# A change to a kernel

A Trainium2 kernel in Tile for eight cores. Each change is traced through the code before it is run; then its result is given, and at the end why.

## The inputs

From the reference program:

~~~python
kernel_name = 'mk_vit_tower_postln_d1_tok_img1024_r4_8a078d'
~~~

The reference program's inputs, by name, type and shape, before any split over the cores:

~~~text
x: bfloat16 [16, 3, 96, 96]
L0_tok_W: bfloat16 [768, 256]
L0_attn_ln1_g: bfloat16 [256]
L0_attn_ln1_b: bfloat16 [256]
L0_attn_Wqkv: bfloat16 [256, 768]
L0_attn_bqkv: bfloat16 [768]
L0_attn_Wo: bfloat16 [256, 256]
L0_attn_bo: bfloat16 [256]
L0_attn_ln2_g: bfloat16 [256]
L0_attn_ln2_b: bfloat16 [256]
L0_attn_W1: bfloat16 [256, 1024]
L0_attn_b1: bfloat16 [1024]
L0_attn_W2: bfloat16 [1024, 256]
L0_attn_b2: bfloat16 [256]
L0_ffn_W1: bfloat16 [8, 256, 1024]
L0_ffn_b1: bfloat16 [8, 1024]
L0_ffn_W2: bfloat16 [8, 1024, 256]
L0_ffn_b2: bfloat16 [8, 256]
L0_ffn_Wr: bfloat16 [256, 8]
L0_ffn_br: bfloat16 [8]
~~~

## The kernel

This version passes the check below.

~~~python
import numpy as np
import ml_dtypes
from concourse import bass, mybir
from concourse.libnrt import PhysicalAddress, get_dma_mask_from_physical, logical_to_physical_core_id
from concourse.masks import make_identity
BF = mybir.dt.bfloat16
F32 = mybir.dt.float32
U32 = mybir.dt.uint32
ACT = mybir.ActivationFunctionType
ALU = mybir.AluOpType
AX = mybir.AxisListType
EPS = 1e-5
GRP = [list(range(8))]
_PHYS = [logical_to_physical_core_id(lg, 0, trn_type="TRN2") for lg in range(128)]
PARTNER = {_PHYS[lg]: _PHYS[lg ^ 1] for lg in range(128)}
NEG = -1e30
def input_shard_spec():
    return {"x": (("core_a", "core_b", "hbm"), None, None, None)}
CL = {}
def _consts():
    parts = []
    off = 0
    def add(name, a):
        nonlocal off
        full = np.zeros((128, a.shape[1]), np.float32)
        full[: a.shape[0]] = a
        CL[name] = (off, a.shape[1])
        off += a.shape[1]
        parts.append(full)
    t = np.arange(72)
    n = t % 36
    b = t // 36
    p = np.arange(128)
    d = p % 16
    inv = 1.0 / 10000.0 ** (np.arange(0, 16, 2, dtype=np.float64) / 16)
    ang = n[None, :] * inv[d % 8][:, None]
    add("cos", np.cos(ang))
    add("sin", np.sin(ang) * np.where(d < 8, -1.0, 1.0)[:, None])
    k36 = np.arange(36)
    add("mS", np.where(k36[None, :] <= n[:, None], 0.0, NEG))
    add("mT", np.where((b[:, None] == b[None, :]) & (n[:, None] <= n[None, :]), 0.0, NEG))
    ip = np.zeros((72, 128))
    ip[t, b * 64 + n] = 1
    add("ip", ip)
    add("bs", p[:, None] // 64 == np.arange(2)[None, :])
    CL["wide"] = off
    add("hm", np.repeat(p[:, None] // 16 % 4 == np.arange(4)[None, :], 144, axis=1))
    d36 = np.zeros((128, 36))
    for bb in range(2):
        d36[bb * 64 + k36, k36] = -1
    add("d36", np.repeat(d36, 8, axis=1))
    CL["split"] = off
    add("io8", np.tile(np.arange(8), (128, 1)))
    add("one", np.ones((128, 1)))
    sl = np.arange(256)
    add("ers", np.tile((sl % 32) * 8 + sl // 32, (128, 1)))
    add("e40", np.tile((32 + np.arange(40)) * 8, (128, 1)))
    add("u8", (t[:, None] < t[None, :]) * 8.0)
    CL["blk"] = off
    add("blk0", (np.arange(4)[:, None] == np.arange(128)[None, :] // 32) * 1.0)
    CL["perm"] = off
    for hb in range(2):
        add(f"perm{hb}", np.tile(np.arange(8) ^ (4 * hb), (128, 1)))
    return np.concatenate(parts, axis=1).astype(ml_dtypes.bfloat16)
def kernel(tc, ins, outs):
    nc = tc.nc
    V, G, A, T, SY = nc.vector, nc.gpsimd, nc.scalar, nc.tensor, nc.sync
    out = outs[0]
    cdat = _consts()
    cdram = nc.inline_tensor(cdat, name="cst")
    from contextlib import ExitStack
    ET = mybir.EngineType
    with ExitStack() as es:
        es.enter_context(tc.manual_schedule(engines={ET.PE, ET.Activation, ET.DVE}))
        wp = es.enter_context(tc.tile_pool(name="wp", bufs=1))
        xr = wp.tile([96, 6, 96], BF, name="xr")
        for q_ in range(6):
            (SY, A, G)[q_ % 3].dma_start(out=xr[q_ * 16 : q_ * 16 + 16], in_=ins["x"][q_ // 3, q_ % 3].rearrange("(g p) w -> p g w", p=16))
        oall = [wp.tile([72, 4, 256], BF, name=f"oall{i}") for i in range(2)]
        zt = wp.tile([128, 512], BF, name="zt")
        V.memset(zt[:], 0.0)
        for i in range(2):
            V.memset(oall[i][:], 0.0)
        yd = wp.tile([128, 2, 2, 128], BF, name="yd")
        zrecv = wp.tile([128, 256], BF, name="zrecv")
        cc = es.enter_context(
            tc.collective(replica_groups=GRP, shared_outs=[oall[0][:], oall[1][:], yd[:], zrecv[:]], sems=4)
        )
        s1, s2, s3, s4 = cc.sems
        def to_partner(dst, src, sem):
            n_eng = 0
            for arm in tc.SwitchCoreId([ET.Pool], n=128):
                phys = PARTNER[arm.pa.phys]
                pa = PhysicalAddress.from_phys(phys)
                mask = get_dma_mask_from_physical(arm.pa.phys, phys)
                n_eng = bin(mask).count("1")
                cc.remote_dma(dst, src, remote_sem=sem, pid=pa.pnc, routing_id=pa.rid, dma_engine_mask=mask)
            cc.wait_inc(sem, n_eng, acquire=[dst])
        wt = wp.tile([96, 8, 256], BF, name="wt")
        idt = wp.tile([128, 128], BF, name="idt")
        make_identity(nc, idt[:])
        cst = wp.tile([128, CL["blk"]], BF, name="cst_sb")
        blk = wp.tile([128, 128], BF, name="blk")
        perm = wp.tile([72, 8], BF, name="perm")
        G.memset(blk[:], 0.0)
        wq = wp.tile([128, 2, 768], BF, name="wq")
        wo = wp.tile([128, 2, 256], BF, name="wo")
        w1 = wp.tile([128, 2, 1024], BF, name="w1")
        w2 = wp.tile([128, 8, 256], BF, name="w2")
        e1 = wp.tile([128, 8, 1024], BF, name="e1")
        e2 = wp.tile([128, 4, 8, 256], BF, name="e2")
        f1 = wp.tile([128, 2, 1024], BF, name="f1")
        f2 = wp.tile([128, 8, 256], BF, name="f2")
        b1t = wp.tile([128, 4, 128], BF, name="b1t")
        b2t = wp.tile([128, 256], BF, name="b2t")
        fb1 = wp.tile([8, 128], BF, name="fb1")
        fb2 = wp.tile([1, 256], BF, name="fb2")
        G.memset(b1t[:], 0.0)
        G.memset(b2t[:], 0.0)
        wr = wp.tile([128, 2, 8], BF, name="wr")
        rwa_ = wp.tile([128, 640], F32, name="rwa")
        rwb_ = wp.tile([128, 128], F32, name="rwb")
        rwc_ = wp.tile([128, 512], F32, name="rwc")
        V.memset(rwa_[:], 0.0)
        G.memset(rwb_[:], 0.0)
        G.memset(rwc_[:], 0.0)
        rwa, rwb, rwc = rwa_[:].bitcast(BF), rwb_[:].bitcast(BF), rwc_[:].bitcast(BF)
        RA = {"L0_attn_bqkv": 0, "L0_attn_ln1_g": 1, "L0_attn_ln1_b": 2, "L0_attn_ln2_g": 3, "L0_attn_ln2_b": 4}
        RB = {"L0_attn_bo": 0, "L0_attn_b2": 4}
        RC = {"L0_attn_b1": 3, "L0_ffn_br": 7}
        def C(nm, p=128):
            if nm == "I":
                return idt[0:p, :]
            o, w = CL[nm]
            return cst[0:p, o : o + w]
        def sel(i, n):
            return C("I")[:, i : i + 1].to_broadcast([128, n])
        def ld(eng, dst, src):
            eng.dma_start(out=dst, in_=src)
        def lr(eng, rw, i, key):
            src = ins[key]
            n = src.shape[-1]
            ld(eng, rw[i : i + 1, 0:n], src[0:1, :] if len(src.shape) == 2 else src[:].unsqueeze(0))
        sp = es.enter_context(tc.tile_pool(name="sp", bufs=1))
        ebase = sp.tile([72, 8], F32, name="ebase")
        epst = sp.tile([72, 1], F32, name="epst")
        G.memset(epst[:], EPS)
        G.memset(ebase[:], float(np.e))
        v17 = sp.tile([72, 16, 17], BF, name="v17")
        G.memset(v17[:], 1.0)
        qbf = sp.tile([128, 640], BF, name="qbf")
        G.memset(qbf[:, 576:640], 0.0)
        split = CL["split"]
        A.preload_act_table_set("natural_log_exp_and_others")
        ld(SY, wt[:], ins["L0_tok_W"].rearrange("(i q) h -> q i h", q=96))
        ld(SY, wq[:], ins["L0_attn_Wqkv"].rearrange("(k p) n -> p k n", p=128))
        def rows(*ks):
            for k_ in ks:
                lr(SY, *((rwb, RB[k_]) if k_ in RB else (rwc, RC[k_])), k_)
        pid = SY.partition_id()
        half = pid % 2
        for k_ in ("L0_attn_ln1_g", "L0_attn_ln1_b", "L0_attn_ln2_g", "L0_attn_ln2_b"):
            lr(SY, rwa, RA[k_], k_)
        ld(SY, cst[:, 0 : CL["wide"]], cdram[:, 0 : CL["wide"]])
        lr(SY, rwa, 0, "L0_attn_bqkv")
        ld(SY, cst[:, CL["wide"] : split], cdram[:, CL["wide"] : split])
        ld(SY, w1[:], ins["L0_attn_W1"].rearrange("(k p) n -> p k n", p=128))
        ld(SY, wo[:], ins["L0_attn_Wo"].rearrange("(k p) n -> p k n", p=128))
        def ew1(j):
            ld(SY, e1[:, 2 * j : 2 * j + 2, :], ins["L0_ffn_W1"][bass.ds(half * 4 + j, 1)].rearrange("e (k p) n -> p (e k) n", p=128))
        ld(SY, w2[:], ins["L0_attn_W2"].rearrange("(k p) n -> p k n", p=128))
        rows("L0_attn_bo", "L0_attn_b2")
        ew1(0)
        rows("L0_attn_b1", "L0_ffn_br")
        ew1(1)
        ld(SY, wr[:], ins["L0_ffn_Wr"].rearrange("(k p) n -> p k n", p=128))
        ld(SY, cst[0:72, split:], cdram[0:72, split : CL["blk"]])
        ew1(2)
        ld(SY, perm[:], cdram[0:72, bass.ds(half * 8 + CL["perm"], 8)])
        ld(SY, blk[0:4], cdram[0:4, CL["blk"] : CL["perm"]])
        ew1(3)
        ld(SY, b1t[0:8], ins["L0_ffn_b1"][bass.ds(half * 4, 4)].rearrange("e (f p) -> f e p", p=128))
        ld(SY, b2t[0:4], ins["L0_ffn_b2"][bass.ds(half * 4, 4), :])
        for j in range(4):
            ld(SY, e2[:, j], ins["L0_ffn_W2"][bass.ds(half * 4 + j, 1)].rearrange("e (f p) n -> p (e f) n", p=128))
        wsw = wp.tile([128, 2, 512], BF, name="wsw")
        sv = wq[:, :, 0:512].rearrange("p k (h x e) -> p k h x e", x=2, e=8)
        dv = wsw[:].rearrange("p k (h x e) -> p k h x e", x=2, e=8)
        for k in range(2):
            for x in range(2):
                G.tensor_copy(out=dv[:, k, :, x, :], in_=sv[:, k, :, 1 - x, :])
        bsv = rwa[0:1, 0:512].rearrange("p (h x e) -> p h x e", x=2, e=8)
        bdv = rwa[0:1, 768:1280].rearrange("p (h x e) -> p h x e", x=2, e=8)
        for x in range(2):
            G.tensor_copy(out=bdv[:, :, x, :], in_=bsv[:, :, 1 - x, :])
        hm_ = cst[:, CL["hm"][0] : CL["hm"][0] + 576].rearrange("p (j t) -> p j t", j=4)
        hf32 = sp.tile([128, 1], F32, name="hf32")
        G.tensor_copy(out=hf32[:], in_=hm_[:, 3, 0:1])
        d36x = cst[:, CL["d36"][0] : CL["d36"][0] + 288].rearrange("p (k h) -> p k h", h=8)
        ph1 = es.enter_context(ExitStack())
        px = ph1.enter_context(tc.psum_pool(name="px", bufs=1))
        ph2 = ExitStack()
        XX = px.tile([128, 1536], F32, name="XX")
        X1, X3 = XX[0:72, 320:576], XX[0:72, 832:1088]
        BA, BB, BC = (XX[:, i * 512 : i * 512 + 512] for i in range(3))
        CUT = 192
        jt = [BC[:, 64:512], True]
        def warm(*ns):
            ns = [min(n, jt[0].shape[-1]) for n in ns]
            return [T.matmul(jt[0][:, 0:n], zt[:, 0:128], zt[:, 0:n], start=jt[1], stop=True, skip_group_check=True) for n in ns]
        pools = [ph2.enter_context(tc.psum_pool(name="pp", bufs=5))]
        def ps(nm, shape, dt=F32):
            return pools[0].tile(shape, dt, name=nm, tag="ps")
        def loose(ws, rs):
            for w in ws:
                for r_ in rs:
                    tc.declare_no_dep(w.ins, r_.ins, reason="other PSUM banks")
        def lstats(i, xin, cut):
            st = sp.tile([72, 2, 6], F32, name=f"st{i}")
            return st, V.bn_stats(out=st[:, 0], in_=xin[:, 0:cut])
        def lnorm(i, xin, o, st, cut, table=None):
            mv = sp.tile([72, 2], F32, name=f"mv{i}")
            ve = sp.tile([72, 1], F32, name=f"ve{i}")
            rs = sp.tile([72, 1], F32, name=f"rs{i}")
            xc = sp.tile([72, 256], BF, name=f"xc{i}")
            if st is None:
                st = sp.tile([72, 1, 6], F32, name=f"st{i}")
            i1 = V.bn_stats(out=st[:, st.shape[1] - 1], in_=xin[:, cut:256])
            V.bn_aggr(out=mv[:], in_=st[:].rearrange("p a b -> p (a b)"))
            A.activation(out=ve[:], in_=mv[:, 1:2], func=ACT.Ln, bias=epst[:])
            A.activation(out=rs[:], in_=ve[:], func=ACT.Exp, scale=-0.5)
            if table:
                A.preload_act_table_set(table)
            i2 = V.tensor_scalar(out=xc[:], in0=xin, scalar1=mv[:, 0:1], scalar2=None, op0=ALU.subtract)
            V.tensor_scalar(out=o, in0=xc[:], scalar1=rs[:], scalar2=None, op0=ALU.mult)
            return [i1, i2]
        def transpose2(pt, src):
            for k in range(2):
                T.transpose(pt[k], src[:, k * 128 : k * 128 + 128], C("I", 72)[:, 0:72])
            return pt
        warm(*[512] * 8)
        xp = sp.tile([96, 16, 36], BF, name="xp")
        xsrc = xr[:].rearrange("p g (x w) -> p w g x", w=16)
        xdst = xp[:].rearrange("p w (g x) -> p w g x", g=6)
        V.tensor_copy(out=xdst[:, 0:9], in_=xsrc[:, 0:9])
        A.activation(out=xdst[:, 9:16], in_=xsrc[:, 9:16], func=ACT.Copy)
        xpf = xp[:].rearrange("p w s -> p (w s)")
        S = [sp.tile([96, 4, 72], BF, name=f"S{hf}") for hf in range(2)]
        for hf in range(2):
            pt = ps(f"ptx{hf}", [96, 288])
            for j in range(3):
                c0 = j * 192 + hf * 96
                T.matmul(pt[:].rearrange("p (r j) -> p j r", j=3)[:, j], xpf[:, c0 : c0 + 96], C("I", 96)[:, 0:96], start=(j == 0), stop=(j == 2), skip_group_check=True)
            src = pt[:].rearrange("p (n i) -> p i n", i=4)
            if hf == 0:
                V.tensor_copy(out=S[hf][:], in_=src)
            else:
                A.activation(out=S[hf][:], in_=src, func=ACT.Copy)
        warm(512)
        jt[1] = False
        head, tail = (0, CUT), (CUT, 256)
        def acc(dst, lhs, rhs, parts=(head, tail), start=False, stop=False):
            return [T.matmul(dst[:, a:b], lhs, rhs[:, a:b], start=start, stop=stop, skip_group_check=True) for a, b in parts]
        def embed(dst, part, start=False, ks=(0, 2, 4, 6, 1, 3, 5, 7)):
            res = []
            for i in ks:
                res += acc(dst, S[i % 2][:, i // 2, :], wt[:, i, :], (part,), start=(start and i == 0))
            return res
        embed(X1, head, True)
        st1, rd = lstats(1, X1, CUT)
        loose(embed(X1, tail, True), [rd])
        cp1 = ps("cp1", [128, 8])
        cols1 = sp.tile([128, 8], F32, name="cols1")
        bcol = sp.tile([128, 2], BF, name="bcol")
        w1s = wp.tile([128, 2, 1024], BF, name="w1s")
        n1 = sp.tile([72, 256], BF, name="n1")
        rds = [rd] + lnorm(1, X1, n1[:], st1, CUT)
        loose(embed(X3, tail, True) + embed(X3, tail) + warm(448), rds)
        for i in range(2):
            for k in range(2):
                T.matmul(cp1[:, 2 * i + k : 2 * i + k + 1], rwa[:, k * 128 : k * 128 + 128], sel(i + 1, 1), start=True, stop=True)
                T.matmul(cp1[:, 4 + 2 * i + k : 5 + 2 * i + k], rwa[:, k * 128 : k * 128 + 128], sel(i + 3, 1), start=True, stop=True)
        embed(X3, head, ks=(0, 2, 4, 6, 1))
        qk = ps("qk", [128, 4, 72])
        sw = ps("sw", [128, 4, 72])
        pt1 = transpose2([ps(f"pt1{k}", [128, 72], BF)[:] for k in range(2)], n1)
        for dst, o in ((qk, 0), (sw, 768)):
            for c in range(4):
                T.matmul(dst[:, c], rwa[:, o + c * 128 : o + c * 128 + 128], sel(0, 72), start=(c == 0), stop=False, skip_group_check=True)
        V.tensor_copy(out=cols1[:], in_=cp1[:])
        G.tensor_copy(out=bcol[:], in_=cols1[:, 6:8])
        for k in range(2):
            G.tensor_scalar(out=w1s[:, k], in0=w1[:, k], scalar1=cols1[:, 4 + k : 5 + k], scalar2=None, op0=ALU.mult)
        nT = sp.tile([128, 2, 72], BF, name="nT")
        V.tensor_scalar(out=nT[:, 0], in0=pt1[0], scalar1=cols1[:, 0:1], scalar2=cols1[:, 2:3], op0=ALU.mult, op1=ALU.add)
        A.activation(out=nT[:, 1], in_=pt1[1], func=ACT.Identity, scale=cols1[:, 1:2], bias=cols1[:, 3:4])
        for dst, w in ((qk, wq), (sw, wsw)):
            for k in range(2):
                for c in range(4):
                    T.matmul(dst[:, c], w[:, k, c * 128 : c * 128 + 128], nT[:, k], start=False, stop=(k == 1), skip_group_check=True)
        vps = ps("vps", [72, 256])
        T.matmul(vps[:], sel(0, 72), rwa[:, 512:768], start=True, stop=False)
        for k in range(2):
            T.matmul(vps[:], nT[:, k], wq[:, k, 512:768], start=False, stop=(k == 1))
        t1 = sp.tile([128, 4, 72], BF, name="t1")
        t2 = sp.tile([128, 4, 72], BF, name="t2")
        r = sp.tile([128, 4, 72], BF, name="r")
        cosb = C("cos").unsqueeze(1).to_broadcast([128, 4, 72])
        sinb = C("sin").unsqueeze(1).to_broadcast([128, 4, 72])
        V.tensor_tensor(out=t1[:], in0=qk[:], in1=cosb, op=ALU.mult)
        V.tensor_tensor(out=t2[:], in0=sw[:], in1=sinb, op=ALU.mult)
        V.tensor_tensor(out=r[:], in0=t1[:], in1=t2[:], op=ALU.add)
        A.activation(out=v17[:, :, 0:16], in_=vps[:].rearrange("p (h d) -> p h d", d=16), func=ACT.Copy)
        V.tensor_tensor(out=qbf[:, 0:432].rearrange("p (j t) -> p j t", j=3),
                        in0=r[:, 0:2].rearrange("p c t -> p (c t)").unsqueeze(1).to_broadcast([128, 3, 144]), in1=hm_[:, 0:3], op=ALU.mult)
        A.activation(out=qbf[:, 432:576], in_=r[:, 0:2].rearrange("p c t -> p (c t)"), func=ACT.Copy, scale=hf32[:])
        qb = qbf[:, 0:576].rearrange("p (j c b q) -> p c b j q", j=4, c=2, b=2)
        m = sp.tile([128, 16], BF, name="m")
        md = sp.tile([128, 2, 36, 8], BF, name="md")
        scs = []
        for c in range(2):
            sc = ps(f"sc{c}", [128, 8, 36])
            scs.append(sc)
            T.matmul(sc[:], C("ip", 72), C("mS", 72).unsqueeze(1).to_broadcast([72, 8, 36]), start=True, stop=False,
                     skip_group_check=True)
        sTs = [ps(f"sT{g}", [72, 2, 4, 36]) for g in range(4)]
        def sT_mask(g):
            T.matmul(sTs[g][:], C("I", 72)[:, 0:72], C("mT", 72).rearrange("p (b q) -> p b q", b=2).unsqueeze(2).to_broadcast([72, 2, 4, 36]),
                     start=True, stop=False, skip_group_check=True)
        def sT_main(g):
            p0 = g % 2 * 64
            T.matmul(sTs[g][:], r[p0 : p0 + 64, 2 + g // 2, :], qb[p0 : p0 + 64, g // 2], start=False, stop=False, skip_group_check=True)
        for g in range(3):
            sT_mask(g)
        embed(X3, head, ks=(0, 2, 4, 6))
        for u in range(2):
            sc = scs[u]
            for j in range(4):
                for c in range(2):
                    for b in range(2):
                        q0 = j * 144 + c * 72 + b * 36
                        T.matmul(sc[b * 64 : b * 64 + 64, c * 4 + j, :], qbf[u * 64 : u * 64 + 64, q0 : q0 + 64],
                                 r[u * 64 : u * 64 + 64, 2 + c, b * 36 : b * 36 + 36], start=False, stop=True, skip_group_check=True)
        for u in range(2):
            V.tensor_reduce(out=m[:, u * 8 : u * 8 + 8], in_=scs[u][:], axis=AX.X, op=ALU.max)
            V.tensor_tensor(out=md[:, u], in0=d36x, in1=m[:, u * 8 : u * 8 + 8].unsqueeze(1).to_broadcast([128, 36, 8]), op=ALU.mult)
        for g in range(3):
            sT_main(g)
        embed(X3, head, ks=(1, 3))
        sT_mask(3)
        sT_main(3)
        pT = sp.tile([72, 16, 72], BF, name="pT")
        for g in (0, 2, 1, 3):
            for b in range(2):
                T.matmul(sTs[g][:, b], C("bs")[:, b : b + 1].to_broadcast([128, 72]),
                         md[:, g % 2, :, (g // 2) * 4 : (g // 2) * 4 + 4].rearrange("p j h -> p h j"), start=False, stop=True, skip_group_check=True)
            A.activation(out=pT[:, g * 4 : g * 4 + 4].rearrange("p h (b q) -> p b h q", b=2), in_=sTs[g][:], func=ACT.Exp, scale=0.25)
        acc(X1, sel(0, 72), rwb[:, 0:256])
        on = sp.tile([72, 256], BF, name="on")
        onv = on[:].rearrange("p (c u h d) -> p u c h d", c=2, u=2, d=16)
        for u in range(2):
            ops_ = ps(f"ops{u}", [72, 8, 17])
            for i in range(8):
                hh = i // 4 * 8 + u * 4 + i % 4
                T.matmul(ops_[:, i, :], pT[:, hh, :], v17[:, hh, :], start=True, stop=True)
            acc(X3, sel(4 * u, 72), rwb[:, 0:256])
            if u == 0:
                embed(X3, head, ks=(5, 7))
            rz = sp.tile([72, 8], F32, name=f"rz{u}")
            V.reciprocal(out=rz[:], in_=ops_[:, :, 16])
            V.tensor_tensor(out=onv[:, u], in0=ops_[:, :, 0:16].rearrange("p (c h) d -> p c h d", c=2),
                            in1=rz[:].rearrange("p (c h) -> p c h", c=2).unsqueeze(3).to_broadcast([72, 2, 4, 16]), op=ALU.mult)
        embed(X3, head, ks=(3, 5, 7))
        warm(448)
        ph2.close()
        pb = ph1.enter_context(tc.psum_pool(name="pb", bufs=1, reuse_waits="tile"))
        hps = [pb.tile([128, 8, 64], F32, name=f"hps{g}") for g in range(4)]
        pools[0] = ph1.enter_context(tc.psum_pool(name="pc", bufs=1, reuse_waits="tile"))
        jt[:] = hps[3][:].rearrange("p f s -> p (f s)"), True
        pto = transpose2([ps("pto", [128, 72], BF)[:], hps[0][:].rearrange("p f s -> p (f s)").bitcast(BF)[:, 0:72]], on)
        warm(256)
        oT = sp.tile([128, 2, 72], BF, name="oT")
        V.tensor_copy(out=oT[:, 0], in_=pto[0])
        A.activation(out=oT[:, 1], in_=pto[1], func=ACT.Copy)
        for k in range(2):
            acc(X1, oT[:, k], wo[:, k, :], stop=(k == 1))
        def bias_h(g):
            T.matmul(hps[g][:], b1t[:, g, :], C("I")[:, 0:8].unsqueeze(2).to_broadcast([128, 8, 64]),
                     start=True, stop=False, skip_group_check=True)
        warm(512)
        gps = [hps[g][:].rearrange("p f s -> p (f s)")[:, 0:144].rearrange("p (f t) -> p f t", f=2) for g in range(4)]
        for f in range(8):
            T.matmul(gps[f // 2][:, f % 2], rwc[:, f * 128 : f * 128 + 128], sel(3, 72), start=(f % 2 == 0), stop=False, skip_group_check=True)
            for k in range(2):
                T.matmul(gps[f // 2][:, f % 2], w1[:, k, f * 128 : f * 128 + 128], bcol[:, k : k + 1].to_broadcast([128, 72]),
                         start=False, stop=False, skip_group_check=True)
        n2 = sp.tile([72, 256], BF, name="n2")
        lnorm(2, X1, n2[:], None, 0, "gelu_and_others")
        for k in range(2):
            acc(X3, oT[:, k], wo[:, k, :])
        pt2 = ps("pt2", [128, 2, 72], BF)
        transpose2([pt2[:, 0], pt2[:, 1]], n2)
        mT = sp.tile([128, 2, 72], BF, name="mT")
        V.tensor_copy(out=mT[:], in_=pt2[:])
        gT = sp.tile([128, 8, 72], BF, name="gT")
        for g in range(4):
            for k in range(2):
                for f in (2 * g, 2 * g + 1):
                    T.matmul(gps[g][:, f % 2], w1s[:, k, f * 128 : f * 128 + 128], mT[:, k], start=False, stop=(k == 1), skip_group_check=True)
            A.activation(out=gT[:, g * 2 : g * 2 + 2], in_=gps[g], func=ACT.Gelu)
        for part in (head, tail):
            for f in range(8):
                ws = acc(X3, gT[:, f], w2[:, f, :], (part,), stop=(f == 7))
                if part == tail:
                    loose(ws, [rd])
            if part == head:
                st3, rd = lstats(3, X3, CUT)
        A.preload_act_table_set("natural_log_exp_and_others")
        yb = sp.tile([72, 256], BF, name="yb")
        rds = [rd] + lnorm(3, X3, yb[:], st3, CUT, "gelu_and_others")
        for g in range(4):
            bias_h(g)
        jt[0] = BA
        loose(warm(512, 512), rds)
        pt3 = ps("pt3", [128, 2, 72], BF)
        for k in range(2):
            T.transpose(pt3[:, k, :], yb[:, k * 128 : k * 128 + 128], C("I", 72)[:, 0:72])
        yT = sp.tile([128, 2, 72], BF, name="yT")
        V.tensor_copy(out=yT[:], in_=pt3[:])
        lps = BA[0:72, 0:8]
        jt[0] = BC
        loose([T.matmul(lps, sel(7, 72), rwc[:, 0:8], start=True, stop=False)], rds)
        warm(512, 256)
        for k in range(2):
            T.matmul(lps, yT[:, k], wr[:, k, :], start=False, stop=(k == 1))
        mx = sp.tile([72, 8], F32, name="mx")
        ix = sp.tile([72, 8], U32, name="ix")
        rl = [V.max(out=mx[:], in_=lps)]
        rl.append(V.max_index(out=ix[:], in_max=mx[:], in_values=lps))
        oh = sp.tile([72, 8], BF, name="oh")
        V.tensor_tensor(out=oh[:], in0=perm[:], in1=ix[:, 0:1].to_broadcast([72, 8]), op=ALU.is_equal)
        ld_ = sp.tile([72, 8], F32, name="ld_")
        rl.append(V.tensor_scalar(out=ld_[:], in0=lps, scalar1=mx[:, 0:1], scalar2=None, op0=ALU.subtract))
        ex = sp.tile([72, 8], F32, name="ex")
        rps = ps("rps", [72, 8])
        T.matmul(rps[:], C("I", 72)[:, 0:72], C("io8", 72), start=True, stop=False)
        loose(warm(512, 512, 256), rl)
        T.matmul(rps[:], C("u8", 72), oh[:], start=False, stop=True)
        op_ = BA[:, 16:24]
        T.matmul(op_, C("one", 72)[:, 0:1].to_broadcast([72, 128]), oh[:], start=True, stop=True)
        sj = sp.tile([72, 8], F32, name="sj")
        sl = sp.tile([72, 1], F32, name="sl")
        V.tensor_tensor_reduce(out=sj[:], in0=oh[:], in1=rps[:], scale=1.0, scalar=0.0, op0=ALU.mult, op1=ALU.add, accum_out=sl[:])
        loose(warm(512, 512), rl)
        P = sp.tile([72, 256], BF, name="P")
        V.tensor_scalar(out=P[:], in0=C("ers", 72), scalar1=sl[:, 0:1], scalar2=None, op0=ALU.is_equal)
        zbk = [BB, BC]
        gt = sp.tile([72, 1], F32, name="gt")
        ysend = sp.tile([128, 2, 128], BF, name="ysend")
        gE = sp.tile([128, 4, 8, 64], BF, name="gE")
        zs = sp.tile([128, 2, 256], BF, name="zs")
        Pg = sp.tile([72, 256], BF, name="Pg")
        PgT = sp.tile([128, 2, 72], BF, name="PgT")
        keys = sp.tile([1, 8], F32, name="keys")
        kmx = sp.tile([1, 8], F32, name="kmx")
        kix = sp.tile([1, 8], U32, name="kix")
        top = sp.tile([1, 8], mybir.dt.int32, name="top")
        gix = sp.tile([1, 8], mybir.dt.int32, name="gix")
        def w1mm(j, fs):
            for f in fs:
                for k in range(2):
                    T.matmul(hps[j][:, f].rearrange("p (s n) -> p s n", s=2), e1[:, 2 * j + k, f * 128 : f * 128 + 128],
                             yd[:, :, k, j * 32 : j * 32 + 32], start=False, stop=(k == 1), skip_group_check=True)
        def w2mm(g, z, c0, before=()):
            n = z.shape[-1]
            for f in range(8):
                for j in range(4):
                    i_ = T.matmul(z[32 * j : 32 * j + 32, :], gE[:, j, f, 32 * g : 32 * g + 32], e2[:, j, f, c0 : c0 + n],
                             start=False, stop=(f == 7), skip_group_check=True)
                    loose([i_], before)
            return [V.tensor_copy(out=zs[:, g, c0 : c0 + n], in_=z)]
        ws = [T.matmul(zbk[k][:, 0:128], yb[:, k * 128 : k * 128 + 128], P[:, 128:256], start=True, stop=True) for k in range(2)]
        dl = ps("dl", [128, 2, 128])
        for k in range(2):
            T.matmul(dl[:, k], yb[:, k * 128 : k * 128 + 128], P[:, 0:128], start=True, stop=True)
        rd = V.tensor_copy(out=ysend[:, 0], in_=zbk[0][:, 0:128])
        loose([rd], ws[1:])
        loose([A.activation(out=ysend[:, 1], in_=zbk[1][:, 0:128], func=ACT.Copy)], [rd])
        to_partner(yd[:, 1], ysend[:], s1)
        V.tensor_copy(out=yd[:, 0], in_=dl[:])
        warm(512)
        cut = 160
        fps = XX[0:72, 512 - cut : 768 - cut]
        zps = [BC[:, 0:cut], BB[:, 128 : 384 - cut], ps("zl", [128, cut])[:], hps[0][:].rearrange("p f s -> p (f s)")[:, 128 : 384 - cut]]
        def bias_z(z, c0):
            T.matmul(z, blk[:], b2t[:, c0 : c0 + z.shape[-1]], start=True, stop=False, skip_group_check=True)
        for i in range(3):
            bias_z(zps[i], i % 2 * cut)
        lhead, ltail = (0, cut), (cut, 256)
        acc(fps, C("I", 72)[:, 0:72], yb, (lhead,), start=True)
        acc(fps, C("I", 72)[:, 0:72], yb, (ltail,))
        G.tensor_tensor(out=ex[:], in0=ebase[:], in1=ld_[:], op=ALU.pow)
        V.scalar_tensor_tensor(out=keys[:], in0=op_[0:1], scalar=8.0, in1=perm[0:1], op0=ALU.mult, op1=ALU.add)
        V.max(out=kmx[:], in_=keys[:])
        V.tensor_copy(out=top[:], in_=kmx[:])
        V.max_index(out=kix[:], in_max=kmx[:], in_values=keys[:])
        V.tensor_scalar(out=gix[:], in0=top[:], scalar1=7, scalar2=None, op0=ALU.bitwise_and)
        es_ = sp.tile([72, 1], F32, name="es_")
        V.tensor_reduce(out=es_[:], in_=ex[:], axis=AX.X, op=ALU.add)
        V.reciprocal(out=gt[:], in_=es_[:])
        V.tensor_scalar(out=Pg[:], in0=P[:], scalar1=gt[:], scalar2=None, op0=ALU.mult)
        lo, hi = range(4), range(4, 8)
        for fs in (lo, hi):
            for j in range(4):
                w1mm(j, fs)
                A.activation(out=gE[:, j, fs[0] : fs[0] + 4], in_=hps[j][:, fs[0] : fs[0] + 4], func=ACT.Gelu)
        ptp = hps[0][:].rearrange("p f s -> p (f s)").bitcast(BF)[:, 0:144].rearrange("p (g t) -> p g t", g=2)
        for g in range(2):
            T.transpose(ptp[:, g, :], Pg[:, g * 128 : g * 128 + 128], C("I", 72)[:, 0:72])
        bias_z(zps[3], cut)
        V.tensor_copy(out=PgT[:], in_=ptp)
        spare = hps[2][:].rearrange("p f s -> p (f s)")
        topv = nc.values_load(top[0:1, 0:1], engines=[ET.PE, ET.Activation, ET.DVE], min_val=0, max_val=583,
                              skip_runtime_bounds_check_because="the value is only compared")
        w2mm(1, zps[1], cut, w2mm(1, zps[0], 0))
        to_partner(zrecv[:], zs[:, 1], s2)
        sv_, sp_, sa_, sd_ = (tc.alloc_semaphore(n) for n in ("ovf_v", "ovf_p", "ovf_a", "ovf_d"))
        sle = sp.tile([72, 1], F32, name="sle")
        P2 = sp.tile([72, 40], BF, name="P2")
        Pg2 = sp.tile([72, 40], BF, name="Pg2")
        yd2 = sp.tile([128, 2, 40], BF, name="yd2")
        gE2 = sp.tile([128, 8, 40], BF, name="gE2")
        zs2 = sp.tile([40, 256], BF, name="zs2")
        PgT2 = sp.tile([40, 72], BF, name="PgT2")
        ob = sp.tile([72, 256], BF, name="ob")
        def last(tag):
            A.preload_act_table_set("natural_log_exp_and_others")
            for h in range(2):
                w2mm(0, zps[2 + h], cut * h)
            acc(fps, PgT[:, 1, :], zrecv, (lhead,))
            acc(fps, PgT[:, 0, :], zs[:, 0, :], (lhead,), stop=True)
            st, rd_ = lstats(tag, fps, cut)
            ws_ = acc(fps, PgT[:, 1, :], zrecv, (ltail,)) + acc(fps, PgT[:, 0, :], zs[:, 0, :], (ltail,), stop=True)
            loose(ws_, [rd_])
            lnorm(tag, fps, ob[:], st, cut)
        with tc.If(topv <= 263, preferred_fallthrough_block=True) as cmp:
            last(4)
        with cmp.Else():
            evs = [nc.values_load(kix[0:1, r : r + 1], engines=[ET.DVE], min_val=0, max_val=7) for r in range(2)]
            gvs = [nc.values_load(gix[0:1, r : r + 1], engines=[ET.Activation], min_val=0, max_val=7) for r in range(2)]
            with tc.tile_critical(name="ovf", sync_engine=ET.PE):
                cnt = {"v": 0, "p": 0, "a": 0, "d": 0}
                sems = {"v": sv_, "p": sp_, "a": sa_, "d": sd_}
                def done(k, inst, by=1):
                    inst.then_inc(sems[k], by)
                    cnt[k] += by
                def wait(eng, k):
                    eng.wait_ge(sems[k], cnt[k])
                pj = spare.bitcast(BF)
                hp2 = spare[:, 0:320].rearrange("p (f s) -> p f s", f=8)
                for r in range(2):
                    ev, gv = evs[r], gvs[r]
                    if r:
                        wait(A, "p")
                    for dst, src in (
                        (f1[:], ins["L0_ffn_W1"][bass.ds(gv, 1)].rearrange("e (k p) n -> p (e k) n", p=128)),
                        (f2[:], ins["L0_ffn_W2"][bass.ds(gv, 1)].rearrange("e (f p) n -> p (e f) n", p=128)),
                        (fb1[:], ins["L0_ffn_b1"][bass.ds(gv, 1)].rearrange("e (f p) -> (e f) p", p=128)),
                        (fb2[:], ins["L0_ffn_b2"][bass.ds(gv, 1), :]),
                    ):
                        done("d", A.dma_start(out=dst, in_=src), 16)
                    done("v", V.tensor_tensor(out=sle[:], in0=sl[:], in1=C("io8", 72)[:, bass.ds(ev, 1)], op=ALU.subtract))
                    wait(V, "v")
                    done("v", V.tensor_scalar(out=P2[:], in0=C("e40", 72), scalar1=sle[:], scalar2=None, op0=ALU.is_equal))
                    wait(V, "v")
                    done("v", V.tensor_scalar(out=Pg2[:], in0=P2[:], scalar1=gt[:], scalar2=None, op0=ALU.mult))
                    wait(T, "v")
                    for k in range(2):
                        i_ = T.matmul(spare[:, k * 40 : k * 40 + 40], yb[:, k * 128 : k * 128 + 128], P2[:], start=True, stop=True,
                                      skip_group_check=True)
                    done("p", i_)
                    wait(V, "p")
                    done("v", V.tensor_copy(out=yd2[:].rearrange("p k s -> p (k s)"), in_=spare[:, 0:80]))
                    wait(T, "v")
                    done("p", T.transpose(pj[0:40, 0:72], Pg2[:], C("I", 72)[:, 0:72]))
                    wait(V, "p")
                    done("v", V.tensor_copy(out=PgT2[:], in_=pj[0:40, 0:72]))
                    wait(T, "v")
                    wait(T, "d")
                    T.matmul(hp2, fb1[:], C("I", 8)[:, 0:8].unsqueeze(2).to_broadcast([8, 8, 40]),
                             start=True, stop=False, skip_group_check=True)
                    for f in range(8):
                        for k in range(2):
                            i_ = T.matmul(hp2[:, f], f1[:, k, f * 128 : f * 128 + 128],
                                          yd2[:, k], start=False, stop=(k == 1), skip_group_check=True)
                    done("p", i_)
                    wait(A, "p")
                    done("a", A.activation(out=gE2[:], in_=hp2, func=ACT.Gelu))
                    wait(T, "a")
                    wait(T, "v")
                    T.matmul(spare[0:40, 0:256], C("one", 1)[:, 0:1].to_broadcast([1, 40]), fb2[:], start=True, stop=False,
                             skip_group_check=True)
                    for f in range(8):
                        i_ = T.matmul(spare[0:40, 0:256], gE2[:, f], f2[:, f, :], start=False,
                                      stop=(f == 7), skip_group_check=True)
                    done("p", i_)
                    wait(V, "p")
                    done("v", V.tensor_copy(out=zs2[:], in_=spare[0:40, 0:256]))
                    wait(T, "v")
                    for a_, b_ in (lhead, ltail):
                        i_ = T.matmul(fps[:, a_:b_], PgT2[:], zs2[:, a_:b_], start=False, stop=False, skip_group_check=True)
                    done("p", i_)
                    wait(V, "p")
            last(5)
        for arm in tc.SwitchCoreId([ET.Pool]):
            rank = arm.logical % 8
            peers = [logical_to_physical_core_id(arm.logical - rank + r, arm.node_id_4, trn_type="TRN2") for r in range(8)]
            pa = PhysicalAddress.from_phys(peers[0], node_id=arm.node_id_4)
            masks = [get_dma_mask_from_physical(p_, peers[0]) for p_ in peers]
            hf = rank // 4
            cc.remote_dma(oall[hf][:, rank % 4, :], ob[:], remote_sem=(s3, s4)[hf], pid=pa.pnc, routing_id=pa.rid, dma_engine_mask=masks[rank])
            if rank == 0:
                for i in range(2):
                    cc.wait_inc((s3, s4)[i], sum(bin(m_).count("1") for m_ in masks[4 * i : 4 * i + 4]), acquire=[oall[i][:]])
        for i in range(2):
            SY.dma_start(out=out.rearrange("b n d -> (b n) d").rearrange("(r t) d -> t r d", t=72)[:, 4 * i : 4 * i + 4], in_=oall[i][:])
~~~

## The check

Each version is built for the chip and then run in the instruction-level simulator with its race detector on. The run must end, and the outputs must be finite and agree with the reference within bounds. A version can fail by a data race, a semaphore race, a deadlock, NaN or inf, wrong values, a read of memory that it has not written, or a refusal by the build. The simulator fills memory that was never written with NaN and refuses most reads of bytes that still belong to an earlier tile. Tile gives a tile its slot at its first write; tiles of one tag take their slots in the order in which the code first writes them, while other ready work may be reordered; a deadlock over slots is found when the kernel is built.

## Change 1, to the kernel above

~~~diff
--- before.py
+++ after.py
@@ -388,26 +388,32 @@
             T.matmul(hps[g][:], b1t[:, g, :], C("I")[:, 0:8].unsqueeze(2).to_broadcast([128, 8, 64]),
                      start=True, stop=False, skip_group_check=True)
         warm(512)
-        gps = [hps[g][:].rearrange("p f s -> p (f s)")[:, 0:144].rearrange("p (f t) -> p f t", f=2) for g in range(4)]
-        for f in range(8):
-            T.matmul(gps[f // 2][:, f % 2], rwc[:, f * 128 : f * 128 + 128], sel(3, 72), start=(f % 2 == 0), stop=False, skip_group_check=True)
-            for k in range(2):
-                T.matmul(gps[f // 2][:, f % 2], w1[:, k, f * 128 : f * 128 + 128], bcol[:, k : k + 1].to_broadcast([128, 72]),
-                         start=False, stop=False, skip_group_check=True)
+        gbk = [hps[g][:].rearrange("p f s -> p (f s)") for g in range(4)]
+        gps = [BA[:, 0:72].unsqueeze(1)] + [gbk[i][:, 0 : 72 * n].rearrange("p (f t) -> p f t", t=72) for i, n in enumerate((1, 2, 2, 2))]
+        gfs = [(0,), (1,), (2, 3), (4, 5), (6, 7)]
+        def bias_g(g):
+            for q_, f in enumerate(gfs[g]):
+                T.matmul(gps[g][:, q_], rwc[:, f * 128 : f * 128 + 128], sel(3, 72), start=(q_ == 0), stop=False, skip_group_check=True)
+                for k in range(2):
+                    T.matmul(gps[g][:, q_], w1[:, k, f * 128 : f * 128 + 128], bcol[:, k : k + 1].to_broadcast([128, 72]),
+                             start=False, stop=False, skip_group_check=True)
+        for g in range(1, 5):
+            bias_g(g)
         n2 = sp.tile([72, 256], BF, name="n2")
         lnorm(2, X1, n2[:], None, 0, "gelu_and_others")
         for k in range(2):
             acc(X3, oT[:, k], wo[:, k, :])
+        bias_g(0)
         pt2 = ps("pt2", [128, 2, 72], BF)
         transpose2([pt2[:, 0], pt2[:, 1]], n2)
         mT = sp.tile([128, 2, 72], BF, name="mT")
         V.tensor_copy(out=mT[:], in_=pt2[:])
         gT = sp.tile([128, 8, 72], BF, name="gT")
-        for g in range(4):
+        for g, fs in enumerate(gfs):
             for k in range(2):
-                for f in (2 * g, 2 * g + 1):
-                    T.matmul(gps[g][:, f % 2], w1s[:, k, f * 128 : f * 128 + 128], mT[:, k], start=False, stop=(k == 1), skip_group_check=True)
-            A.activation(out=gT[:, g * 2 : g * 2 + 2], in_=gps[g], func=ACT.Gelu)
+                for q_, f in enumerate(fs):
+                    T.matmul(gps[g][:, q_], w1s[:, k, f * 128 : f * 128 + 128], mT[:, k], start=False, stop=(k == 1), skip_group_check=True)
+            A.activation(out=gT[:, fs[0] : fs[0] + len(fs)], in_=gps[g], func=ACT.Gelu)
         for part in (head, tail):
             for f in range(8):
                 ws = acc(X3, gT[:, f], w2[:, f, :], (part,), stop=(f == 7))
~~~

### Trace

1. The hunk, part by part.
- `gps` grows from four entries to five. Entry 0 is `BA[:, 0:72].unsqueeze(1)`, in the first bank of `XX`. Entries 1 to 4 lie in `hps[0]` to `hps[3]`, with 1, 2, 2 and 2 slices of 72 columns.
- `gfs` lists the f chunks for each entry, and `bias_g(g)` issues the bias matmuls that stood inline.
- `for g in range(1, 5): bias_g(g)` stands before `lnorm(2, ...)`. `bias_g(0)` stands after `acc(X3, oT[:, k], wo[:, k, :])`.
- The main loop walks `gfs` and issues five Gelu activations where there were four. No semaphore, pool, tag or allocated tile changes.

2. Shapes and indices.
- `enumerate((1, 2, 2, 2))` gives i=0,n=1: `gbk[0][:, 0:72]` as [128,1,72]. For i=1..3 it gives `[:, 0:144]` as [128,2,72].
- g=0: fs=(0,), output `gT[:, 0:1]`, [128,1,72], input [128,1,72].
- g=1: fs=(1,), output `gT[:, 1:2]`. g=2: `gT[:, 2:4]`. g=4: `gT[:, 6:8]`.
- All eight chunks 0 to 7 appear once, and `w2[:, f, :]` still pairs with `gT[:, f]`. The bias uses the same f for `rwc` and `w1` as the main product does for `w1s`. The mapping is consistent.

3. Banks. `XX` is 1536 fp32 columns: BA is 0:512, BB 512:1024, BC 1024:1536. `X1` is 320:576, so its first 192 columns (the head) are in BA and its last 64 in BB. `X3` is 832:1088: head 192 columns in BB, tail 64 in BC. `gps[0]` is columns 0:72 of BA, disjoint in bytes from `X1`, but in the same bank and the same quadrants 0 to 2.

4. Does the `start=True` of `bias_g(0)` destroy a live sum? The Trainium skill's PSUM page says that a `first_mm` matmul clears the written-bits of the whole 2 KiB bank over the quadrants written, and leaves the data. M is 128, so all four quadrants of BA lose their bits.
- The sums in BA then are the `X1` head. Its last accumulation is `acc(X1, oT[:, k], wo[:, k, :], stop=(k == 1))`, earlier on the PE.
- After it, `X1` is only read, by `lnorm(2, X1, ...)`. No later line adds to `X1`; the second residual is in `X3`, which receives embed, bias, attention and MLP by itself.
- `X3` lies in BB and BC, which this matmul does not touch. Its bits stay set, so `acc(X3, gT[:, f], w2[:, f, :], ...)` still adds.
The clear costs nothing that is read later.

5. Does the first write of `gps[0]` collide with the Vector reads of `X1`? The reads are `bn_stats(... in_=xin[:, 0:256])` (cut is 0) and `V.tensor_scalar(out=xc[:], in0=xin, ...)`. Both touch BA; the next op reads `xc` in SBUF.
- `bias_g(0)` is written after both, in the same tile `XX`, and no `loose` names it, so the dependency of a PE write on an earlier DVE read of the same bank stands.
- In addition `acc(X3, oT[:, k], ...)` with `head` writes BB, which both reads also touch (the `X1` tail is there). Those matmuls come before `bias_g(0)` on the PE, whose order is manual, and carry the wait on the subtract.
This is the reason the call is placed where it is; the order holds.

6. The accumulation of `gps[0]`: rwc matmul with `start=True`, two `bcol` matmuls with `start=False`, then after `mT` two `w1s` matmuls with stop at k=1. Does anything between them write BA or clear its bits?
- Between lie `transpose2([pt2[:, 0], pt2[:, 1]], n2)`, into a tile of pool `pc`, and nothing else on the PE. The `warm` calls are all earlier or later, and `jt[0]` then points to `hps[3]`.
The sum is complete: bias plus two products.

7. The other entries. For `hps[0]` the old content is `pto[1]`, a bf16 transpose in its first 36 words, read by `A.activation(out=oT[:, 1], in_=pto[1], ...)`. `bias_g(1)` writes there with `start=True`, after that read by the tracked dependency on tile `hps[0]`, and `acc(X1, oT[:, k], ...)` before it needs `oT` anyway. For `hps[3]` the earlier `warm(512)` filled the bank, and `bias_g(4)` starts with `start=(q_ == 0)`. Within a two-slice entry, q_=1 has `start=False`: its columns 72:144 have clear bits after q_=0's `start`, so they are overwritten, then added to. Sound.

8. The Gelu read of `gps[0]`: ACT reads BA while the PE goes on. The next PE writes are to `hps[0]` to `hps[3]`, then `X3` head in BB. BA is not written until `jt[0] = BA` and `loose(warm(512, 512), rds)`. The `loose` releases those matmuls only from the Vector reads of `lstats(3, ...)` and `lnorm(3, ...)`; the wait on the ACT read is kept. Besides, `acc(X3, gT[:, 0], ...)` reads `gT` and precedes on the PE, so that Gelu has finished. Could DVE read BA at the same time? Its reads of BA ended before `n2`, which feeds `mT` and thus the Gelu; `st3` reads the BB head after every Gelu. No bank is shared in time.

9. Uninitialised data: `gps[0]` covers 128 partitions, and the matmul writes all 128 at 72 columns, the exact region read. `bcol` and `rwc` row 3 are set as before, with `bcol` from `cols1`, both earlier. `w1s` is written by G before, and tracked.

10. Later users of BA: `warm(512, 512)` with `jt[1]` True, `lps` with `start=True`, `op_` with `start=True`, and `fps` with `start=True` on its head. Each begins a new sum, so residue from `gps[0]` never enters. Every new matmul carries `skip_group_check=True`, and `gps[0]` ends with stop before `lps` opens its group.

11. Legality: ACT reads PSUM and writes SBUF; each output has 72 columns within one bank; the sixth and later gelu uses need no other table, as `gelu_and_others` was loaded in `lnorm(2, ...)`. SBUF and PSUM totals are unchanged.

12. Weighing: the riskiest new access is `bias_g(0)` into BA beside the `X1` reads; `acc(X3, oT[:, k], wo[:, k, :])` ahead of it and the tracking on `XX` close it, and `X1` is dead after `lnorm(2, ...)`. No fault was found; the forecast is that the version passes.

Verdict before the run: it passes the check (chance of passing: 92 in 100).

### Result

The version passed the check.

## Why change 1 passed

A near version failed with a data race:

~~~text
concourse.bass_interp.WorkerRaceCondition: Worker process crashed during simulation: 1 (exit code 1), 2 (exit code 1), 3 (exit code 1), 4 (exit code 1), 5 (exit code 1), 6 (exit code 1), 7 (exit code 1), 8 (exit code 1)
Worker 1 raised bass_rust.RaceCondition: Single-core race (core 0)
READ(gT_524) without proper synchronization with prior op WRITE(gT_524) which is Activation instruction #17, but this READ is only synchronized with Activation instructions through #16.
[cut]
~~~

From that version to this one:

~~~diff
--- before.py
+++ after.py
@@ -414,16 +414,12 @@
                 for q_, f in enumerate(fs):
                     T.matmul(gps[g][:, q_], w1s[:, k, f * 128 : f * 128 + 128], mT[:, k], start=False, stop=(k == 1), skip_group_check=True)
-            rg = A.activation(out=gT[:, fs[0] : fs[0] + len(fs)], in_=gps[g], func=ACT.Gelu)
-            if g == 0:
-                rg0 = rg
+            A.activation(out=gT[:, fs[0] : fs[0] + len(fs)], in_=gps[g], func=ACT.Gelu)
         for part in (head, tail):
             for f in range(8):
                 ws = acc(X3, gT[:, f], w2[:, f, :], (part,), stop=(f == 7))
-                loose(ws, [rg0])
                 if part == tail:
                     loose(ws, [rd])
             if part == head:
                 st3, rd = lstats(3, X3, CUT)
-                loose([rd], [rg0])
         A.preload_act_table_set("natural_log_exp_and_others")
         yb = sp.tile([72, 256], BF, name="yb")
~~~

The change puts f chunk 0 into `BA[:, 0:72]`, so three hand-offs must hold.

First, the Vector reads of `X1` in `lnorm(2, X1, ...)` must end before `bias_g(0)` writes that bank. The call stands after them on the same tile `XX`, behind `acc(X3, oT[:, k], wo[:, k, :])`, and no `loose` names them.

Second, its `start=True` clears the written-bits of BA over all four quadrants, as the PSUM page states. No later line adds to `X1`, and `X3` lies in BB and BC.

Third, the first Gelu's result must reach the PE. `acc(X3, gT[:, f], w2[:, f, :], ...)` at f=0 reads `gT[:, 0]`, which the activation for `fs = (0,)` writes. Nothing here removes that edge.

The near version removed it. `loose(ws, [rg0])` declares no dependency between those matmuls and the first Gelu, for "other PSUM banks". BA against BB or BC justifies that for PSUM, but the pair also shares `gT` in SBUF. The message names a read of `gT_524` synchronised with Activation only through #16, while the writer is #17: the f=0 matmul and `rg0`, since only f=0 reads what `rg0` writes and the edges from the other four Gelus stay. The deciding rule comes from code and message: `declare_no_dep` names two instructions, not one buffer, so it takes away their true dependency too.

On a chip. No chip run of this version is shown, and a pass in the simulator leaves that open.

The trace in hindsight. The forecast was right. Step 8 decided it: the f=0 matmul "reads `gT` and precedes on the PE, so that Gelu has finished", the very edge the near version cut. Steps 4 and 5 close the bank sharing with `X1`.

Step 11 is false twice. "each output has 72 columns" holds for g=0 and 1 only; g=2, 3 and 4 have 2 × 72 = 144. "the sixth and later gelu uses need no other table, as `gelu_and_others` was loaded in `lnorm(2, ...)`" is wrong: `A.preload_act_table_set("natural_log_exp_and_others")` follows the fifth Gelu, and `lnorm(3, ...)` loads the gelu set again. Neither touches the outcome.

Steps 5 and 7 leaned on the builder's tracking of `XX` and `hps[0]`; the pass agrees with it in the simulator.

To carry over. When a result moves into a PSUM tile shared with other data and a `declare_no_dep` excuses the pair by bank, check every other buffer the two instructions share: here `gT` carried a real write-to-read dependency.
